# A change to a kernel

A Trainium2 kernel in raw Bass. Each change is traced through the code before it is run; then its result is given, and at the end why.

## The reference

~~~python
import numpy as np
import jax
import jax.numpy as jnp
def _softmax(x, axis=-1):
    return jax.nn.softmax(x, axis=axis)
def _gelu(x):
    return jax.nn.gelu(x, approximate=True)
def _silu(x):
    return jax.nn.silu(x)
def _sigmoid(x):
    return jax.nn.sigmoid(x)
def _layernorm(x, axis=-1, eps=1e-5):
    m = jnp.mean(x, axis=axis, keepdims=True)
    v = jnp.var(x, axis=axis, keepdims=True)
    return (x - m) / jnp.sqrt(v + eps)
def _scatter_add(tgt, idx, src, axis=0):
    return tgt.at[idx].add(src)
def _segment_sum(src, seg, n):
    return jax.ops.segment_sum(src, seg, n)
kernel_name = 'mk_adj_resnorm_d1_adj_256_f7d502'
def setup_inputs(seed: int = 0):
    np.random.seed(seed)
    _w = jnp.asarray
    def _rec_inputs():
        import jax
        import jax.numpy as jnp
        _gk = jax.random.key(seed)
        x = -0.0005146 + 1 * jax.random.normal(jax.random.fold_in(_gk, 1), (8, 2048, 256), jnp.float32)
        _a = jax.random.bernoulli(jax.random.fold_in(_gk, 2), 0.00195312, (8, 2048, 2048))
        adj = _a.astype(jnp.int32)
        return x, adj
    x, adj = _rec_inputs()
    def _L0_gnn_setup():
        import jax, jax.numpy as jnp
        import numpy as np
        B, N, C, OUT, S = (4, 2048, 256, 256, 25)
        DENSITY = 0.008
        key = jax.random.key(seed)
        kA, kX, kW = jax.random.split(key, 3)
        A = jax.random.bernoulli(kA, DENSITY, (B, N, N)).astype(jnp.int32)
        X = jax.random.normal(kX, (B, N, C), dtype=jnp.float32)
        W = jax.random.normal(kW, (2 * C, OUT), dtype=jnp.float32) * np.float32(1.0 / np.sqrt(2 * C))
        b = jnp.zeros((OUT,), dtype=jnp.float32)
        return {'A': A, 'X': X, 'W': W, 'b': b}
    _L0_gnn_all = _L0_gnn_setup()
    _L0_gnn_in = {k: v for k, v in _L0_gnn_all.items() if k in ('W', 'b', )}
    del _L0_gnn_all
    return {
        "x": x,
        "adj": adj,
        "L0_gnn_W": _L0_gnn_in["W"],
        "L0_gnn_b": _L0_gnn_in["b"],
    }
def reference(x, adj, L0_gnn_W, L0_gnn_b):
    import jax
    import jax.numpy as jnp
    def _L0_gnn_ref(A, X, W, b):
        import jax, jax.numpy as jnp
        import numpy as np
        B, N, C, OUT, S = (4, 2048, 256, 256, 25)
        DENSITY = 0.008
        mask = A != 0
        neg_inf = jnp.float32(-jnp.inf)
        pri = -jnp.arange(N, dtype=jnp.float32)
        scores = jnp.where(mask, pri, neg_inf)
        vals, idx = jax.lax.top_k(scores, S)
        valid = vals > neg_inf
        feats = jax.vmap(lambda x, i: x[i])(X, idx)
        feats = jnp.where(valid[..., None], feats, neg_inf)
        agg = feats.max(axis=2)
        degree = mask.sum(axis=-1)
        agg = jnp.where((degree <= S)[..., None], jnp.maximum(agg, 0.0), agg)
        h = jnp.concatenate([X, agg], axis=-1)
        out = jax.nn.relu(jnp.einsum('bnf,fo->bno', h, W) + b)
        return out
    x = _layernorm(x + _L0_gnn_ref(adj, x, L0_gnn_W, L0_gnn_b), axis=-1)
    return x
_drawn_inputs = setup_inputs
def setup_inputs(seed=0):
    import zlib
    import numpy as np
    out = dict(_drawn_inputs(seed))
    spreads = {'L0_gnn_b': (0.0, 0.1)}
    factors = {}
    for name, (base, spread) in spreads.items():
        noise = np.random.default_rng([zlib.crc32(name.encode()), seed]).standard_normal(out[name].shape)
        drawn = base * np.exp(spread * noise) if base else spread * noise
        out[name] = jnp.asarray(drawn.astype(out[name].dtype))
    for name, factor in factors.items():
        out[name] = (out[name] * factor).astype(out[name].dtype)
    return out
~~~

## The kernel

This version passes the check below. Parts that the changes do not touch are left out, as marked.

~~~python
from contextlib import ExitStack
import concourse.bass as bass
from concourse import mybir
P = 128
ALU = mybir.AluOpType
ACT = mybir.ActivationFunctionType
AX_X = mybir.AxisListType.X
BF16 = mybir.dt.bfloat16
F16 = mybir.dt.float16
F32 = mybir.dt.float32
I32 = mybir.dt.int32
U32 = mybir.dt.uint32
S = 25
SLOTS = 6
WORD = 16
QUARTERS = 4
PARTS = 3
UNROLL = 4
RANKS = 32
RING = 5
EPS = 1e-5
LOWEST = -3.4028234663852886e38
TRANSPOSE, PREFIX, FETCH, EXTRAS, MERGE, PROJECT, NORM, SCALE, STORE = 1, 2, 3, 4, 6, 7, 8, 9, 10
AHEAD = 13
LEAD = 3
WARM = 12
def graph_layer(nc, x, adj, w, b, out):
    B, N, C = x.shape
    TILES = B * N // P
    CHUNKS = N // P
    CPQ = CHUNKS // QUARTERS
    GROUPS = N // WORD
    GPC = P // WORD
    K = 2 * C // P
# ... lines 35 to 38 left out
    with ExitStack() as ctx:
        def sb(name, shape, dt=F32):
            return ctx.enter_context(nc.sbuf_tensor(name, shape, dt))
        def ps(name, shape, dt=F32):
            return ctx.enter_context(nc.psum_tensor(name, shape, dt))
        def sem(name):
            return ctx.enter_context(nc.semaphore(name))
        adj_t = sb("adj_t", [P, 4, N], I32)
# ... lines 47 to 53 stand in the diff
        column = sb("column", [P, 2, 8, WORD])
        found = sb("found", [P, 2, 8, WORD])
        extras = sb("extras", [P, 4, 8])
        valid = sb("valid", [P, 4, 8])
        offset = sb("offset", [P, 2, 8])
        index = sb("index", [P, 4, 8], U32)
        gathered = sb("gathered", [P, 2, SLOTS, C])
        part_max = sb("part_max", [P, 2, QUARTERS, C])
        half_max = sb("half_max", [P, 2, C])
        chunk_max = sb("chunk_max", [P, 4, C])
        merged = sb("merged", [P, 2, C])
        agg = sb("agg", [P, 2, C])
        x_t = sb("x_t", [P, 4, C])
        h_T = sb("h_T", [P, 2, K, P])
        y_t = sb("y_t", [P, 4, C])
        stats = sb("stats", [P, 2, 6])
        mean_var = sb("mean_var", [P, 4, 2])
        std = sb("std", [P, 4])
        rstd = sb("rstd", [P, 4])
        shift = sb("shift", [P, 4])
        out_t = sb("out_t", [P, 2, C])
        x_live = sb("x_live", [P, CHUNKS, PARTS, C], BF16)
        x_next = sb("x_next", [P, CHUNKS, PARTS, C], BF16)
        x_ahead = sb("x_ahead", [P, 4, C])
        x_rest = sb("x_rest", [P, C])
        iota_i = sb("iota_i", [P, P], I32)
        ident_f = sb("ident_f", [P, P])
        ident_b = sb("ident_b", [P, P], BF16)
        first_w = sb("first_w", [P, P], BF16)
        word_i = sb("word_i", [P, GPC], I32)
# ... lines 84 to 94 stand in the diff
        eps_t = sb("eps_t", [P, 1])
        own_i = sb("own_i", [P, UNROLL], I32)
        local_i = sb("local_i", [P, UNROLL], I32)
        own_f = sb("own_f", [P, UNROLL])
        local_f = sb("local_f", [P, UNROLL])
        crowded = sb("crowded", [P, 1])
# ... lines 101 to 106 left out
        floor = sb("floor", [P, 1])
        from_end = sb("from_end", [P, 1])
        mask_ps = ps("mask_ps", [P, 8, P], BF16)
        prefix_ps = ps("prefix_ps", [P, CPQ, P])
        fetch_ps = ps("fetch_ps", [P, 2, CPQ, C])
# ... lines 112 to 122 stand in the diff
        x_landed = [sem(f"x_landed_{r}") for r in range(4)]
        rows_landed = [sem(f"rows_landed_{r}") for r in range(2)]
        out_stored = [sem(f"out_stored_{r}") for r in range(2)]
        signed = sem("signed")
        mask_full = sem("mask_full")
        mask_ready = sem("mask_ready")
        prefix_full = sem("prefix_full")
# ... lines 130 to 136 stand in the diff
        agg_ready = sem("agg_ready")
        h_full = sem("h_full")
        h_ready = sem("h_ready")
        linear_full = sem("linear_full")
        y_ready = sem("y_ready")
        var_ready = sem("var_ready")
        std_ready = sem("std_ready")
# ... lines 144 to 150 stand in the diff
        flag_ready = sem("flag_ready")
        g_desc = sem("g_desc")
        g_adj_landed = sem("g_adj_landed")
        g_x_landed = sem("g_x_landed")
        g_adj_used = sem("g_adj_used")
# ... lines 156 to 161 left out
        g_linear_ready = sem("g_linear_ready")
# ... lines 163 to 169 left out
        def wait(eng, s, value, gate=None):
            if isinstance(value, int):
                if value > 0:
                    eng.wait_ge(s, value)
            else:
                eng.wait_ge(s, value)
                if gate is not None:
                    eng.sem_inc(gate, 1)
        def run_steps(eng, step):
            for s in range(WARM):
                step(s, s % UNROLL)
            with eng.Fori(WARM // UNROLL, TILES // UNROLL) as g:
                for u in range(UNROLL):
                    step(g * UNROLL + u, u)
            for s in range(TILES, TILES + STORE + 1):
                step(s, s % UNROLL)
        def alive(t):
            return not isinstance(t, int) or 0 <= t < TILES
# ... lines 188 to 190 left out
        def landed(eng, sems, t, u, lag, per=16, gate=None):
            ring = len(sems)
            r = (u - lag) % ring
            if isinstance(t, int):
                eng.wait_ge(sems[r], per * (t // ring + 1))
            else:
                wait(eng, sems[r], (t - r) * (per // ring) + per, gate)
        def dram(ap, t):
# ... lines 199 to 212 stand in the diff
            load_adj(0, 0)
            sp.dma_start(w_t[:], w.rearrange("(k p) n -> p k n", p=P)).then_inc(consts_landed, 16)
# ... lines 215 to 230 stand in the diff
                    load_ahead(sp, a, (u + AHEAD + 1) % 4)
                t = s - (PROJECT - 2)
                if alive(t):
                    wait(sp, y_ready, t - 3, sp_gate)
                    r = (u - (PROJECT - 2)) % 4
                    sp.dma_start(x_t[:, r, :], dram(x_tiles, t)).then_inc(x_landed[r], 16)
                t = s - STORE
                if alive(t):
                    wait(sp, out_ready, t + 1, sp_gate)
                    r = (u - STORE) % 2
                    sp.dma_start(dram(out_tiles, t), out_t[:, r, :]).then_inc(out_stored[r], 16)
# ... lines 242 to 252 left out
            with sp.If(flag > 0):
                with sp.Fori(0, TILES) as t:
                    wait(sp, g_adj_used, t + 1, sp_gate)
                    sp.dma_start(adj_t[:, 0, :], dram(adj_tiles, t)).then_inc(g_adj_landed, 16)
                    wait(sp, g_scale_ready, t + 1, sp_gate)
                    sp.dma_start(x_t[:, 0, :], dram(x_tiles, t)).then_inc(g_x_landed, 16)
                    wait(sp, g_out_ready, t + 1, sp_gate)
                    sp.dma_start(dram(out_tiles, t), out_t[:, 0, :]).then_inc(g_out_stored, 16)
                    wait(sp, g_out_stored, 16 * (t + 1), sp_gate)
        @block.gpsimd
        def _(pool):
            chain = [0]
            def done(ins):
                chain[0] += 1
                ins.then_inc(pool_gate, 1)
                pool.wait_ge(pool_gate, chain[0])
# ... lines 269 to 275 stand in the diff
            G.memset(eps_t[:], EPS)
            chain[0] = 2
            pool.wait_ge(pool_gate, 2)
            done(G.affine_select(out=ident_f[:], in_=ident_f[:], compare_op=ALU.not_equal, fill=1.0, base=0,
                                 pattern=[[-1, P]], channel_multiplier=1))
            done(G.iota(iota_i[:], [[1, P]], base=0, channel_multiplier=-1))
            done(G.iota(word_i[:], [[-WORD, GPC]], base=0, channel_multiplier=1))
            done(G.iota(bits[:, 0, 0, :], [[1, WORD]], base=0, channel_multiplier=0))
# ... lines 284 to 328 stand in the diff
            with pool.If(flag > 0):
                G.iota(adj_t[:, 1, :], [[-1, N]], base=N, channel_multiplier=0).then_inc(g_desc, 1)
                G.iota(own_i[:, 0:1], [[0, 1]], base=-P, channel_multiplier=1).then_inc(g_desc, 1)
                with pool.Fori(0, TILES) as t:
                    wait(pool, g_index_ready, t + 1, pool_gate)
                    for j in range(S):
                        wait(pool, g_rows_free, t * S + (j + 1), pool_gate)
                        G.indirect_dma_start(
                            out=gathered[:, 0, j % RING, :], out_offset=None, in_=x_rows[:, :],
                            in_offset=bass.IndirectOffsetOnAxis(ap=g_index[:, j:j + 1], axis=0),
                        ).then_inc(g_row_landed[j % RING], 16)
# ... lines 340 to 345 stand in the diff
                ins.then_inc(dve_chain, 1)
                return count[0]
            def need(n):
                dve.wait_ge(dve_chain, n)
            dve.wait_ge(pool_consts, 1)
            done(V.tensor_copy(ident_b[:], ident_f[:]))
# ... lines 352 to 354 left out
            need(done(V.tensor_scalar(bits[:, 0, 1, :], bits[:, 0, 1, :], GROUPS, None, ALU.bitwise_or)))
            need(done(V.tensor_tensor(bit_of[:], bits[:, 0, 1, :], bits[:, 0, 0, :], ALU.logical_shift_left)))
            done(V.tensor_scalar(place[:], bits[:, 0, 0, :], 1.0, None, ALU.add))
            need(done(V.tensor_copy(group_row[0:1, :], bits[0:1, 1].rearrange("p a b -> p (a b)"))))
            need(done(V.tensor_copy(word_b[:], word_i[:])))
            for j in range(WORD):
# ... lines 361 to 366 stand in the diff
                for q in range(QUARTERS):
                    V.tensor_copy(x_live[:, q * CPQ:(q + 1) * CPQ], x_next[:, q * CPQ:(q + 1) * CPQ]).then_inc(x_copied, 1)
            def step(s, u):
                if u == 0:
                    if count[0]:
                        need(count[0])
                        dve.sem_clear(dve_chain)
                        count[0] = 0
                    need(done(V.tensor_scalar(own_i[:], own_i[:], UNROLL * P, None, ALU.add)))
# ... lines 376 to 474 stand in the diff
            dve.wait_ge(flag_summed, 2)
            V.tensor_scalar(crowded_i[:], words_ps[0:1, 0:1], 0.0, None, ALU.is_gt).then_inc(flag_ready, 1)
# ... lines 477 to 483 stand in the diff
                dve.sem_inc(g_adj_used, 1)
                dve.sem_inc(g_scale_ready, 1)
                dve.sem_inc(g_rows_free, RING)
                with dve.Fori(0, TILES) as t:
                    dve.sem_clear(dve_chain)
                    count[0] = 0
# ... lines 490 to 495 left out
                    dve.sem_inc(g_adj_used, 1)
# ... lines 497 to 506 left out
                    for j in range(S):
# ... lines 508 to 514 left out
                        dve.sem_inc(g_rows_free, 1)
                    dve.sem_inc(g_agg_ready, 1)
# ... lines 517 to 520 left out
                    dve.sem_inc(g_var_ready, 1)
                    wait(dve, g_std_ready, t + 1)
                    need(done(V.reciprocal(rstd[:, 0:1], std[:, 0:1])))
                    need(done(V.scalar_tensor_tensor(shift[:, 0:1], mean_var[:, 0, 0:1], -1.0, rstd[:, 0:1], ALU.mult, ALU.mult)))
                    dve.sem_inc(g_scale_ready, 1)
        @block.tensor
        def _(pe):
            T = nc.tensor
# ... lines 529 to 572 stand in the diff
                        wait(pe, fetch_read, QUARTERS * t + (q - 1), pe_gate)
                        wait(pe, first_ready, QUARTERS * t + (q + 1))
                        for c in range(q * CPQ, (q + 1) * CPQ):
                            for k in range(PARTS):
# ... lines 577 to 588 stand in the diff
            pe.wait_ge(flag_ready, 1)
            flag = pe.value_load(crowded_i[0:1, 0:1], min_val=0, max_val=1)
            with pe.If(flag > 0):
                with pe.Fori(0, TILES) as t:
                    wait(pe, g_x_landed, 16 * (t + 1), pe_gate)
                    wait(pe, g_agg_ready, t + 1, pe_gate)
                    for k in range(K):
                        src = x_t[:, 0, :] if k < K // 2 else agg[:, 0, :]
                        c = (k % (K // 2)) * P
                        last = T.transpose(h_ps[:, k, :], src[:, c:c + P], ident_f[:])
                    last.then_inc(g_transposed, 1)
# ... lines 600 to 636 stand in the diff
                if alive(t):
                    r4 = (u - NORM) % 4
                    wait(act, var_ready, t + 1)
                    A.activation(std[:, r4:r4 + 1], mean_var[:, r4, 1:2], ACT.Sqrt, bias=eps_t[:, 0:1]).then_inc(std_ready, 1)
                t = s - SCALE
                if alive(t):
                    r4, r2 = (u - SCALE) % 4, (u - SCALE) % 2
                    if not isinstance(t, int):
                        wait(act, out_stored[r2], (t - r2) * 8)
                    elif t >= 2:
                        act.wait_ge(out_stored[r2], 16 * (t // 2))
                    wait(act, scale_ready, t + 1)
                    A.activation(out_t[:, r2, :], y_t[:, r4, :], ACT.Identity, bias=shift[:, r4:r4 + 1],
                                 scale=rstd[:, r4:r4 + 1]).then_inc(out_ready, 1)
# ... lines 651 to 683 left out
~~~

## The check

Each version is built for the chip and then run in the instruction-level simulator with its race detector on. The run must end, and the outputs must be finite and agree with the reference within bounds. A version can fail by a data race, a semaphore race, a deadlock, NaN or inf, wrong values, a read of memory that it has not written, or a refusal by the build. The simulator fills memory that was never written with NaN and refuses most reads of bytes that still belong to an earlier tile.

## Change 1, to the kernel above

~~~diff
--- before.py
+++ after.py
@@ -47,7 +47,7 @@
         sign_t = sb("sign_t", [P, 2, N], BF16)
         mask_T = sb("mask_T", [P, 4, CHUNKS, P], BF16)
         first_T = sb("first_T", [P, 4, CHUNKS, P], BF16)
-        extra_T = sb("extra_T", [P, 2, CHUNKS, P], BF16)
+        g_key = sb("g_key", [P, N], F16)
         top_words = sb("top_words", [P, 2, 8], I32)
         group_id = sb("group_id", [P, 2, 8], I32)
         bits = sb("bits", [P, 2, 8, WORD], I32)
@@ -84,11 +84,15 @@
         word_a = sb("word_a", [P, GPC])
         word_b = sb("word_b", [P, GPC])
         word_w = sb("word_w", [P, GPC], BF16)
+        word_less = sb("word_less", [P, GPC], BF16)
         bit_of = sb("bit_of", [P, WORD], I32)
         place = sb("place", [P, WORD])
         group_row = sb("group_row", [1, GROUPS], BF16)
         ones_b = sb("ones_b", [1, P], BF16)
-        ones_f = sb("ones_f", [1, P])
+        ones_b3 = sb("ones_b3", [PARTS, P], BF16)
+        b_split = sb("b_split", [1, PARTS, C], BF16)
+        b_rest = sb("b_rest", [1, C])
+        b_parts = sb("b_parts", [PARTS, C], BF16)
         ones_col = sb("ones_col", [P, 1])
         w_t = sb("w_t", [P, K, C])
         b_row = sb("b_row", [1, C])
@@ -112,11 +116,13 @@
         words_ps = ps("words_ps", [P, 512])
         h_ps = ps("h_ps", [P, K, P])
         consts_landed = sem("consts_landed")
+        bias_spread = sem("bias_spread")
         pool_consts = sem("pool_consts")
         dve_consts = sem("dve_consts")
         sp_gate = sem("sp_gate")
         pool_gate = sem("pool_gate")
         dve_gate = sem("dve_gate")
+        act_gate = sem("act_gate")
         pe_gate = sem("pe_gate")
         adj_landed = [sem(f"adj_landed_{r}") for r in range(4)]
         ahead_landed = [sem(f"ahead_landed_{r}") for r in range(4)]
@@ -130,7 +136,6 @@
         first_ready = sem("first_ready")
         fetch_full = sem("fetch_full")
         fetch_read = sem("fetch_read")
-        extra_ready = sem("extra_ready")
         words_full = sem("words_full")
         words_read = sem("words_read")
         index_ready = sem("index_ready")
@@ -144,7 +149,9 @@
         scale_ready = sem("scale_ready")
         out_ready = sem("out_ready")
         split_done = sem("split_done")
-        split_chain = sem("split_chain")
+        high_ready = sem("high_ready")
+        rest_ready = sem("rest_ready")
+        mid_ready = sem("mid_ready")
         x_copied = sem("x_copied")
         dve_chain = sem("dve_chain")
         flag_summed = sem("flag_summed")
@@ -199,14 +206,18 @@
             if isinstance(t, int):
                 return ap[t]
             return ap[bass.ds(t, 1), :, :].rearrange("a p m -> (a p) m")
+        def part_of(a, k):
+            if isinstance(a, int):
+                return x_next[:, a % CHUNKS, k, :]
+            return x_next[:, bass.ds(a & (CHUNKS - 1), 1), k, :].rearrange("p a f -> p (a f)")
         def load_ahead(sp, a, r):
             t = a % TILES if isinstance(a, int) else a & (TILES - 1)
-            wait(sp, split_done, a - 3, sp_gate)
+            wait(sp, rest_ready, a - 3, sp_gate)
             sp.dma_start(x_ahead[:, r, :], dram(x_tiles, t)).then_inc(ahead_landed[r], 16)
         @block.sync
         def _(sp):
             def load_adj(t, r):
-                wait(sp, signed, t - 3, sp_gate)
+                wait(sp, signed, QUARTERS * (t - 3), sp_gate)
                 sp.dma_start(adj_t[:, r, :], dram(adj_tiles, t)).then_inc(adj_landed[r], 16)
             for a in range(4):
                 load_ahead(sp, a, a)
@@ -215,16 +226,13 @@
             sp.dma_start(b_row[:], b.rearrange("(a n) -> a n", a=1)).then_inc(consts_landed, 16)
             for t in range(1, LEAD):
                 load_adj(t, t)
+            sp.wait_ge(dve_consts, 1)
+            sp.dma_start(b_parts[:], b_split[:]).then_inc(bias_spread, 16)
             for a in range(4, AHEAD + 1):
                 load_ahead(sp, a, a % 4)
             def step(s, u):
-                if isinstance(s, int) and s >= TILES:
-                    pass
-                else:
-                    if not (isinstance(s, int) and s + LEAD >= TILES):
-                        pass
                 t = s + LEAD
-                if alive(t) and not isinstance(t, int) or isinstance(t, int) and t < TILES:
+                if alive(t):
                     load_adj(t, (u + LEAD) % 4)
                 a = s + AHEAD + 1
                 if not isinstance(s, int) or s < TILES:
@@ -269,7 +277,7 @@
             G = nc.gpsimd
             G.memset(ident_f[:], 0.0).then_inc(pool_gate, 1)
             G.memset(word_a[:], 0.0).then_inc(pool_gate, 1)
-            G.memset(ones_f[:], 1.0)
+            G.memset(ones_b3[:], 1.0)
             G.memset(ones_b[:], 1.0)
             G.memset(ones_col[:], 1.0)
             G.memset(crowded[:], 0.0)
@@ -284,45 +292,33 @@
             done(G.iota(bits[:, 1, :, :], [[1, GROUPS]], base=0, channel_multiplier=0))
             done(G.iota(own_i[:], [[P, UNROLL]], base=-2 * UNROLL * P, channel_multiplier=1))
             G.drain().then_inc(pool_consts, 1)
-            split = [0]
-            def split_chunk(a, u):
-                r = (u + AHEAD) % 4 if u is not None else None
-                if u is None:
-                    r = a % 4
-                c = a % CHUNKS if isinstance(a, int) else a & (CHUNKS - 1)
-                dst = x_next[:, c] if isinstance(c, int) else x_next[:, bass.ds(c, 1)].rearrange("p a k f -> p (a k) f")
-                if isinstance(a, int):
-                    pool.wait_ge(ahead_landed[r], 16 * (a // 4 + 1))
-                    wait(pool, x_copied, a // CHUNKS * QUARTERS)
-                else:
-                    wait(pool, ahead_landed[r], (a - r) * 4 + 16, pool_gate)
-                    wait(pool, x_copied, (a >> 4) * QUARTERS, pool_gate)
-                pool.sem_clear(split_chain)
-                src = x_ahead[:, r, :]
-                G.tensor_copy(dst[:, 0, :], src).then_inc(split_chain, 1)
-                pool.wait_ge(split_chain, 1)
-                G.tensor_tensor(x_rest[:], src, dst[:, 0, :], ALU.subtract).then_inc(split_chain, 1)
-                pool.wait_ge(split_chain, 2)
-                G.tensor_copy(dst[:, 1, :], x_rest[:]).then_inc(split_chain, 1)
-                pool.wait_ge(split_chain, 3)
-                G.tensor_tensor(dst[:, 2, :], x_rest[:], dst[:, 1, :], ALU.subtract).then_inc(split_chain, 1)
-                pool.wait_ge(split_chain, 4)
-                pool.sem_inc(split_done, 1)
+            def rest_of(a, r):
+                wait(pool, split_done, a, pool_gate)
+                wait(pool, high_ready, a + 1, pool_gate)
+                G.tensor_tensor(x_rest[:], x_ahead[:, r, :], part_of(a, 0), ALU.subtract).then_inc(rest_ready, 1)
+            def low_of(a):
+                wait(pool, mid_ready, a + 1, pool_gate)
+                G.tensor_tensor(part_of(a, 2), x_rest[:], part_of(a, 1), ALU.subtract).then_inc(split_done, 1)
             for a in range(AHEAD):
-                split_chunk(a, None)
+                rest_of(a, a % 4)
+                low_of(a)
             def step(s, u):
                 if not isinstance(s, int) or s < TILES:
-                    split_chunk(s + AHEAD, u)
+                    rest_of(s + AHEAD, (u + AHEAD) % 4)
                 t = s - EXTRAS
                 if alive(t):
                     wait(pool, index_ready, t + 1, pool_gate)
                     wait(pool, agg_ready, t - 1, pool_gate)
                     r = (u - EXTRAS) % 2
                     for j in range(SLOTS):
+                        if j == SLOTS // 2 and (not isinstance(s, int) or s < TILES):
+                            low_of(s + AHEAD)
                         G.indirect_dma_start(
                             out=gathered[:, r, j, :], out_offset=None, in_=x_rows[:, :],
                             in_offset=bass.IndirectOffsetOnAxis(ap=index[:, (u - EXTRAS) % 4, j:j + 1], axis=0),
                         ).then_inc(rows_landed[r], 16)
+                elif not isinstance(s, int) or s < TILES:
+                    low_of(s + AHEAD)
             run_steps(pool, step)
             pool.wait_ge(flag_ready, 1)
             flag = pool.value_load(crowded_i[0:1, 0:1], min_val=0, max_val=1)
@@ -340,6 +336,7 @@
         @block.vector
         def _(dve):
             V = nc.vector
+            linear = h_ps.ap().rearrange("p k n -> p (k n)")[:, 0:C]
             count = [0]
             def done(ins):
                 count[0] += 1
@@ -361,6 +358,12 @@
                 need(done(V.tensor_scalar(column[:, 0, 0, 0:GPC], word_b[:], float(j), float(GROUPS << j), ALU.is_equal, ALU.mult)))
                 need(done(V.tensor_tensor(word_a[:], word_a[:], column[:, 0, 0, 0:GPC], ALU.add)))
             need(done(V.tensor_copy(word_w[:], word_a[:])))
+            need(done(V.tensor_scalar(word_less[:], word_a[:], -1.0, None, ALU.mult)))
+            dve.wait_ge(consts_landed, 32)
+            need(done(V.tensor_copy(b_split[:, 0, :], b_row[:])))
+            need(done(V.tensor_tensor(b_rest[:], b_row[:], b_split[:, 0, :], ALU.subtract)))
+            need(done(V.tensor_copy(b_split[:, 1, :], b_rest[:])))
+            need(done(V.tensor_tensor(b_split[:, 2, :], b_rest[:], b_split[:, 1, :], ALU.subtract)))
             dve.sem_inc(dve_consts, 1)
             def copy_features(t):
                 wait(dve, split_done, t + CHUNKS, dve_gate)
@@ -376,99 +379,98 @@
                     done(V.tensor_copy(own_f[:], own_i[:]))
                     need(done(V.tensor_scalar(local_i[:], own_i[:], N - 1, None, ALU.bitwise_and)))
                     need(done(V.tensor_scalar(local_f[:], local_i[:], 1.0, None, ALU.add)))
-                t = s - NORM
-                if alive(t):
-                    r4, r2 = (u - NORM) % 4, (u - NORM) % 2
-                    wait(dve, scale_ready, t - 3) if False else None
-                    wait(dve, out_ready, t - 3, dve_gate)
-                    wait(dve, linear_full, t + 1)
-                    n = done(V.scalar_tensor_tensor(y_t[:, r4, :], h_ps.ap().rearrange("p k n -> p (k n)")[:, 0:C], 0.0,
-                                                    x_t[:, r4, :], ALU.max, ALU.add))
-                    need(n)
-                    dve.sem_inc(y_ready, 1)
-                    need(done(V.bn_stats(stats[:, r2, :], y_t[:, r4, :])))
-                    V.bn_aggr(mean_var[:, r4, :], stats[:, r2, :]).then_inc(var_ready, 1)
-                t = s - FETCH
-                if alive(t):
-                    r4, r2 = (u - FETCH) % 4, (u - FETCH) % 2
-                    wait(dve, words_full, t - 1, dve_gate)
-                    wait(dve, first_ready, QUARTERS * (t + 1))
-                    V.tensor_tensor(extra_T[:, r2], mask_T[:, r4], first_T[:, r4], ALU.subtract).then_inc(extra_ready, 1)
-                    if u == FETCH % UNROLL:
-                        if isinstance(t, int):
-                            if t % CHUNKS == 0:
-                                copy_features(t)
+                fetch, words, merge, norm, scale = s - FETCH, s - EXTRAS, s - MERGE, s - NORM, s - SCALE
+                f4, e4, e2, m4, m2 = (u - FETCH) % 4, (u - EXTRAS) % 4, (u - EXTRAS) % 2, (u - MERGE) % 4, (u - MERGE) % 2
+                n4, n2, s4 = (u - NORM) % 4, (u - NORM) % 2, (u - SCALE) % 4
+                f2 = (u - FETCH) % 2
+                step_of = {}
+                def quarter_max(q):
+                    if alive(fetch):
+                        wait(dve, fetch_full, QUARTERS * fetch + (q + 1))
+                        V.tensor_reduce(part_max[:, f2, q, :], fetch_ps[:, q % 2].rearrange("p c f -> p f c"),
+                                        AX_X, ALU.max).then_inc(fetch_read, 1)
+                def merge_slot(j):
+                    if alive(merge):
+                        if j == 0:
+                            landed(dve, rows_landed, merge, u, MERGE, per=16 * SLOTS)
                         else:
-                            with dve.If((t & (CHUNKS - 1)) == 0):
-                                copy_features(t)
-                t = s - EXTRAS
-                if alive(t):
-                    r4, r2 = (u - EXTRAS) % 4, (u - EXTRAS) % 2
-                    wait(dve, words_full, t + 1, dve_gate)
-                    n = done(V.max(top_words[:, r2, :], words_ps[:, 0:GROUPS]))
-                    need(n)
-                    dve.sem_inc(words_read, 1)
-                    n1 = done(V.tensor_scalar(group_id[:, r2, :], top_words[:, r2, :], GROUPS - 1, None, ALU.bitwise_and))
-                    n2 = done(V.tensor_tensor(bits[:, r2], top_words[:, r2, :].unsqueeze(2).to_broadcast([P, 8, WORD]),
+                            need(step_of["merge", j - 1])
+                        have = chunk_max[:, m4, :] if j == 0 else merged[:, (j - 1) % 2, :]
+                        to = agg[:, m2, :] if j == SLOTS - 1 else merged[:, j % 2, :]
+                        ins = V.scalar_tensor_tensor(to, gathered[:, m2, j, :], valid[:, m4, j:j + 1], have, ALU.mult, ALU.max)
+                        if j == SLOTS - 1:
+                            ins.then_inc(agg_ready, 1)
+                        else:
+                            step_of["merge", j] = done(ins)
+                if u == FETCH % UNROLL and alive(fetch):
+                    if not isinstance(fetch, int):
+                        with dve.If((fetch & (CHUNKS - 1)) == 0):
+                            copy_features(fetch)
+                    elif fetch % CHUNKS == 0:
+                        copy_features(fetch)
+                quarter_max(0)
+                if alive(words):
+                    wait(dve, words_full, words + 1, dve_gate)
+                    V.max(top_words[:, e2, :], words_ps[:, 0:GROUPS]).then_inc(words_read, 1)
+                merge_slot(0)
+                if alive(words):
+                    wait(dve, words_read, words + 1)
+                    a = done(V.tensor_scalar(group_id[:, e2, :], top_words[:, e2, :], GROUPS - 1, None, ALU.bitwise_and))
+                    b_ = done(V.tensor_tensor(bits[:, e2], top_words[:, e2, :].unsqueeze(2).to_broadcast([P, 8, WORD]),
                                               bit_of[:].unsqueeze(1).to_broadcast([P, 8, WORD]), ALU.bitwise_and))
-                    need(n1)
-                    n3 = done(V.scalar_tensor_tensor(column[:, r2], group_id[:, r2, :].unsqueeze(2).to_broadcast([P, 8, WORD]),
+                    need(a)
+                    c_ = done(V.scalar_tensor_tensor(column[:, e2], group_id[:, e2, :].unsqueeze(2).to_broadcast([P, 8, WORD]),
                                                      float(WORD), place[:].unsqueeze(1).to_broadcast([P, 8, WORD]),
                                                      ALU.mult, ALU.add))
-                    need(n3)
-                    n4 = done(V.scalar_tensor_tensor(found[:, r2], bits[:, r2], 0.0, column[:, r2], ALU.is_gt, ALU.mult))
-                    need(n4)
-                    n5 = done(V.max(extras[:, r4, :], found[:, r2].rearrange("p a b -> p (a b)")))
-                    need(n5)
-                    done(V.tensor_tensor(crowded[:], crowded[:], extras[:, r4, SLOTS:SLOTS + 1], ALU.max))
-                    col = (u - EXTRAS) % UNROLL
-                    need(done(V.tensor_scalar(valid[:, r4, :], extras[:, r4, :], 0.0, None, ALU.is_gt)))
-                    need(done(V.scalar_tensor_tensor(offset[:, r2, :], extras[:, r4, :], local_f[:, col:col + 1],
-                                                     valid[:, r4, :], ALU.subtract, ALU.mult)))
-                    V.tensor_scalar(index[:, r4, :], offset[:, r2, :], own_f[:, col:col + 1], None, ALU.add).then_inc(index_ready, 1)
-                t = s - FETCH
-                if alive(t):
-                    r4, r2 = (u - FETCH) % 4, (u - FETCH) % 2
-                    for q in range(QUARTERS):
-                        wait(dve, fetch_full, QUARTERS * t + (q + 1))
-                        n = done(V.tensor_reduce(part_max[:, r2, q, :], fetch_ps[:, q % 2].rearrange("p c f -> p f c"),
-                                                 AX_X, ALU.max))
-                        need(n)
-                        dve.sem_inc(fetch_read, 1)
-                    need(done(V.scalar_tensor_tensor(half_max[:], part_max[:, r2, 0:2, :], 0.0, part_max[:, r2, 2:4, :],
-                                                     ALU.max, ALU.max)))
-                    done(V.tensor_tensor(chunk_max[:, r4, :], half_max[:, 0, :], half_max[:, 1, :], ALU.max))
-                t = s - MERGE
-                if alive(t):
-                    r4, r2 = (u - MERGE) % 4, (u - MERGE) % 2
-                    wait(dve, h_full, t - 1, dve_gate)
-                    landed(dve, rows_landed, t, u, MERGE, per=16 * SLOTS, gate=dve_gate)
-                    have = chunk_max[:, r4, :]
-                    for j in range(SLOTS):
-                        to = agg[:, r2, :] if j == SLOTS - 1 else merged[:, j % 2, :]
-                        n = done(V.scalar_tensor_tensor(to, gathered[:, r2, j, :], valid[:, r4, j:j + 1], have, ALU.mult, ALU.max))
-                        need(n)
-                        have = to
-                    dve.sem_inc(agg_ready, 1)
-                t = s - SCALE
-                if alive(t):
-                    r4 = (u - SCALE) % 4
-                    wait(dve, std_ready, t + 1)
-                    need(done(V.reciprocal(rstd[:, r4:r4 + 1], std[:, r4:r4 + 1])))
-                    V.scalar_tensor_tensor(shift[:, r4:r4 + 1], mean_var[:, r4, 0:1], -1.0, rstd[:, r4:r4 + 1],
+                merge_slot(1)
+                quarter_max(1)
+                if alive(words):
+                    need(c_)
+                    d_ = done(V.scalar_tensor_tensor(found[:, e2], bits[:, e2], 0.0, column[:, e2], ALU.is_gt, ALU.mult))
+                merge_slot(2)
+                if alive(words):
+                    need(d_)
+                    e_ = done(V.max(extras[:, e4, :], found[:, e2].rearrange("p a b -> p (a b)")))
+                if alive(norm):
+                    wait(dve, linear_full, norm + 1)
+                    V.scalar_tensor_tensor(y_t[:, n4, :], linear, 0.0, x_t[:, n4, :], ALU.max, ALU.add).then_inc(y_ready, 1)
+                if alive(words):
+                    need(e_)
+                    f_ = done(V.tensor_scalar(valid[:, e4, :], extras[:, e4, :], 0.0, None, ALU.is_gt))
+                    done(V.tensor_tensor(crowded[:], crowded[:], extras[:, e4, SLOTS:SLOTS + 1], ALU.max))
+                merge_slot(3)
+                if alive(words):
+                    need(f_)
+                    g_ = done(V.scalar_tensor_tensor(offset[:, e2, :], extras[:, e4, :], local_f[:, u:u + 1],
+                                                     valid[:, e4, :], ALU.subtract, ALU.mult))
+                quarter_max(2)
+                if alive(words):
+                    need(g_)
+                    V.tensor_scalar(index[:, e4, :], offset[:, e2, :], own_f[:, u:u + 1], None, ALU.add).then_inc(index_ready, 1)
+                merge_slot(4)
+                if alive(norm):
+                    wait(dve, y_ready, norm + 1)
+                    h_ = done(V.bn_stats(stats[:, n2, :], y_t[:, n4, :]))
+                merge_slot(5)
+                if alive(scale):
+                    wait(dve, std_ready, scale + 1)
+                    i_ = done(V.reciprocal(rstd[:, s4:s4 + 1], std[:, s4:s4 + 1]))
+                if alive(norm):
+                    need(h_)
+                    V.bn_aggr(mean_var[:, n4, :], stats[:, n2, :]).then_inc(var_ready, 1)
+                quarter_max(3)
+                if alive(scale):
+                    need(i_)
+                    V.scalar_tensor_tensor(shift[:, s4:s4 + 1], mean_var[:, s4, 0:1], -1.0, rstd[:, s4:s4 + 1],
                                            ALU.mult, ALU.mult).then_inc(scale_ready, 1)
-            for s in range(EXTRAS):
-                step_u = s % UNROLL
-                step(s, step_u)
-            for s in range(EXTRAS, WARM):
-                step(s, s % UNROLL)
-            with dve.Fori(WARM // UNROLL, TILES // UNROLL) as g:
-                for u in range(UNROLL):
-                    step(g * UNROLL + u, u)
-            for s in range(TILES, TILES + STORE + 1):
-                step(s, s % UNROLL)
+                if alive(fetch):
+                    wait(dve, fetch_read, QUARTERS * (fetch + 1))
+                    j_ = done(V.scalar_tensor_tensor(half_max[:], part_max[:, f2, 0:2, :], 0.0, part_max[:, f2, 2:4, :],
+                                                     ALU.max, ALU.max))
+                    need(j_)
+                    done(V.tensor_tensor(chunk_max[:, f4, :], half_max[:, 0, :], half_max[:, 1, :], ALU.max))
+            run_steps(dve, step)
             need(count[0])
-            dve.sem_inc(flag_ready, 0) if False else None
             dve.sem_clear(dve_chain)
             count[0] = 0
             dve.sem_inc(flag_summed, 1)
@@ -477,7 +479,7 @@
             dve.wait_ge(flag_ready, 1)
             flag = dve.value_load(crowded_i[0:1, 0:1], min_val=0, max_val=1)
             with dve.If(flag > 0):
-                key = extra_T[:, 0].rearrange("p c n -> p (c n)").bitcast(F16)
+                key = g_key[:]
                 own, local = own_i[:, 0:1], local_i[:, 0:1]
                 dve.wait_ge(g_desc, 2)
                 need(done(V.tensor_copy(descending[:], adj_t[:, 1, :])))
@@ -529,44 +531,20 @@
             pe.wait_ge(pool_consts, 1)
             pe.wait_ge(dve_consts, 1)
             pe.wait_ge(consts_landed, 32)
+            pe.wait_ge(bias_spread, 16)
             linear = h_ps.ap().rearrange("p k n -> p (k n)")[:, 0:C]
             def step(s, u):
                 t = s - EXTRAS
                 if alive(t):
-                    r2 = (u - EXTRAS) % 2
-                    wait(pe, words_read, t, pe_gate)
-                    wait(pe, extra_ready, t + 1)
+                    r4 = (u - EXTRAS) % 4
+                    wait(pe, words_read, t)
                     for c in range(CHUNKS):
-                        T.matmul(words_ps[:, c * GPC:(c + 1) * GPC], extra_T[:, r2, c, :], word_w[:], start=(c == 0), stop=False,
-                                 skip_group_check=True)
+                        word = words_ps[:, c * GPC:(c + 1) * GPC]
+                        T.matmul(word, mask_T[:, r4, c, :], word_w[:], start=(c == 0), stop=False, skip_group_check=True)
+                        T.matmul(word, first_T[:, r4, c, :], word_less[:], start=False, stop=False, skip_group_check=True)
                     T.matmul(words_ps[:, 0:GROUPS], ones_b[0:1, :], group_row[0:1, :], start=False, stop=True,
                              skip_group_check=True).then_inc(words_full, 1)
-                t = s - PROJECT
-                if alive(t):
-                    r4, r2 = (u - PROJECT) % 4, (u - PROJECT) % 2
-                    landed(pe, x_landed, t, u, PROJECT, gate=pe_gate)
-                    wait(pe, y_ready, t, pe_gate)
-                    wait(pe, agg_ready, t + 1, pe_gate)
-                    for k in range(K):
-                        src = x_t[:, r4, :] if k < K // 2 else agg[:, r2, :]
-                        c = (k % (K // 2)) * P
-                        last = T.transpose(h_ps[:, k, :], src[:, c:c + P], ident_f[:])
-                    last.then_inc(h_full, 1)
                 for q in range(QUARTERS):
-                    t = s - TRANSPOSE
-                    if alive(t):
-                        if q == 0:
-                            wait(pe, signed, t + 1, pe_gate)
-                        wait(pe, mask_ready, QUARTERS * t + q, pe_gate)
-                        for c in range(q * CPQ, (q + 1) * CPQ):
-                            last = T.transpose(mask_ps[:, c - q * CPQ, :], sign_t[:, (u - TRANSPOSE) % 2, c * P:(c + 1) * P], ident_b[:])
-                        last.then_inc(mask_full, 1)
-                    t = s - PREFIX
-                    if alive(t):
-                        wait(pe, first_ready, QUARTERS * t + q, pe_gate)
-                        wait(pe, mask_ready, QUARTERS * t + (q + 1))
-                        T.matmul(prefix_ps[:], first_w[:], mask_T[:, (u - PREFIX) % 4, q * CPQ:(q + 1) * CPQ, :],
-                                 start=True, stop=True).then_inc(prefix_full, 1)
                     t = s - FETCH
                     if alive(t):
                         wait(pe, x_copied, (t // CHUNKS if isinstance(t, int) else (t >> 4)) * QUARTERS + (q + 1), pe_gate)
@@ -577,12 +555,35 @@
                                 last = T.matmul(fetch_ps[:, q % 2, c - q * CPQ, :], first_T[:, (u - FETCH) % 4, c, :],
                                                 x_live[:, c, k, :], start=(k == 0), stop=(k == PARTS - 1))
                         last.then_inc(fetch_full, 1)
+                    t = s - TRANSPOSE
+                    if alive(t):
+                        wait(pe, signed, QUARTERS * t + (q + 1), pe_gate)
+                        wait(pe, mask_ready, QUARTERS * t + q)
+                        for c in range(q * CPQ, (q + 1) * CPQ):
+                            last = T.transpose(mask_ps[:, c - q * CPQ, :], sign_t[:, (u - TRANSPOSE) % 2, c * P:(c + 1) * P], ident_b[:])
+                        last.then_inc(mask_full, 1)
+                    t = s - PREFIX
+                    if alive(t):
+                        wait(pe, first_ready, QUARTERS * t + q, pe_gate)
+                        wait(pe, mask_ready, QUARTERS * t + (q + 1))
+                        T.matmul(prefix_ps[:], first_w[:], mask_T[:, (u - PREFIX) % 4, q * CPQ:(q + 1) * CPQ, :],
+                                 start=True, stop=True).then_inc(prefix_full, 1)
                     t = s - PROJECT
+                    if alive(t) and q == 0:
+                        r4, r2 = (u - PROJECT) % 4, (u - PROJECT) % 2
+                        landed(pe, x_landed, t, u, PROJECT, gate=pe_gate)
+                        wait(pe, y_ready, t, pe_gate)
+                        wait(pe, agg_ready, t + 1, pe_gate)
+                        for k in range(K):
+                            src = x_t[:, r4, :] if k < K // 2 else agg[:, r2, :]
+                            c = (k % (K // 2)) * P
+                            last = T.transpose(h_ps[:, k, :], src[:, c:c + P], ident_f[:])
+                        last.then_inc(h_full, 1)
                     if alive(t) and q == 2:
                         wait(pe, h_ready, t + 1, pe_gate)
                         for k in range(K):
                             T.matmul(linear, h_T[:, (u - PROJECT) % 2, k, :], w_t[:, k, :], start=(k == 0), stop=False)
-                        T.matmul(linear, ones_f[0:1, :], b_row[0:1, :], start=False, stop=True).then_inc(linear_full, 1)
+                        T.matmul(linear, ones_b3[:], b_parts[:], start=False, stop=True).then_inc(linear_full, 1)
             run_steps(pe, step)
             pe.wait_ge(flag_summed, 1)
             T.matmul(words_ps[0:1, 0:1], crowded[:, 0:1], ones_col[:, 0:1], start=True, stop=True).then_inc(flag_summed, 1)
@@ -600,37 +601,50 @@
                     wait(pe, g_h_ready, t + 1, pe_gate)
                     for k in range(K):
                         T.matmul(linear, h_T[:, 0, k, :], w_t[:, k, :], start=(k == 0), stop=False)
-                    T.matmul(linear, ones_f[0:1, :], b_row[0:1, :], start=False, stop=True).then_inc(g_linear_ready, 1)
+                    T.matmul(linear, ones_b3[:], b_parts[:], start=False, stop=True).then_inc(g_linear_ready, 1)
         @block.scalar
         def _(act):
             A = nc.scalar
             act.wait_ge(pool_consts, 1)
             linear = h_ps.ap().rearrange("p k n -> p (k n)")[:, 0:C]
+            def high_of(a, r):
+                landed(act, ahead_landed, a, r, 0, gate=act_gate)
+                wait(act, x_copied, (a // CHUNKS if isinstance(a, int) else (a >> 4)) * QUARTERS, act_gate)
+                A.copy(part_of(a, 0), x_ahead[:, r, :]).then_inc(high_ready, 1)
+            def mid_of(a):
+                wait(act, rest_ready, a + 1, act_gate)
+                A.copy(part_of(a, 1), x_rest[:]).then_inc(mid_ready, 1)
+            for a in range(AHEAD):
+                high_of(a, a % 4)
+                mid_of(a)
             def step(s, u):
-                t = s
-                if alive(t):
-                    r = u % 4
-                    wait(act, mask_full, QUARTERS * (t - 1))
-                    landed(act, adj_landed, t, u, 0)
-                    A.activation(sign_t[:, u % 2, :], adj_t[:, r, :], ACT.Sign).then_inc(signed, 1)
                 for q in range(QUARTERS):
+                    t = s
+                    if alive(t):
+                        if q == 0:
+                            wait(act, mask_full, QUARTERS * (t - 1), act_gate)
+                            landed(act, adj_landed, t, u, 0)
+                        part = slice(q * (N // QUARTERS), (q + 1) * (N // QUARTERS))
+                        A.activation(sign_t[:, u % 2, part], adj_t[:, u % 4, part], ACT.Sign).then_inc(signed, 1)
+                    if not isinstance(s, int) or s < TILES:
+                        if q == 0:
+                            high_of(s + AHEAD, (u + AHEAD) % 4)
+                        if q == 2:
+                            mid_of(s + AHEAD)
                     t = s - TRANSPOSE
                     if alive(t):
                         if q == 0:
-                            wait(act, extra_ready, t - 3)
+                            wait(act, words_full, t - 3, act_gate)
                         wait(act, mask_full, QUARTERS * t + (q + 1))
                         A.activation(mask_T[:, (u - TRANSPOSE) % 4, q * CPQ:(q + 1) * CPQ, :], mask_ps[:, 0:CPQ, :],
                                      ACT.Abs).then_inc(mask_ready, 1)
                     t = s - PREFIX
                     if alive(t):
-                        if q == 0:
-                            wait(act, fetch_full, QUARTERS * (t - 3))
                         wait(act, prefix_full, QUARTERS * t + (q + 1))
                         A.activation(first_T[:, (u - PREFIX) % 4, q * CPQ:(q + 1) * CPQ, :], prefix_ps[:],
                                      ACT.Relu).then_inc(first_ready, 1)
                     t = s - PROJECT
-                    if alive(t) and q == 0:
-                        wait(act, linear_full, t - 1)
+                    if alive(t) and q == 1:
                         wait(act, h_full, t + 1)
                         A.copy(h_T[:, (u - PROJECT) % 2], h_ps[:]).then_inc(h_ready, 1)
                 t = s - NORM
~~~

### Trace

1. The diff, hunk by hunk.
- `extra_T` goes; `g_key` [P, N] F16 comes.
- `word_less`, `ones_b3`, `b_split`, `b_rest` and `b_parts` come; `ones_f` goes.
- Semaphores: `bias_spread`, `act_gate`, `high_ready`, `rest_ready` and `mid_ready` come; `extra_ready` and `split_chain` go.
- SP: `load_ahead` waits on `rest_ready`, `load_adj` on `QUARTERS * (t - 3)`, and a DMA fills `b_parts`.
- Pool: the split is shared with Scalar through `rest_of`/`low_of` and `high_of`/`mid_of`.
- Vector: the bias split is added and the whole step is interleaved; the chain is counted through `done`/`need`.
- PE: the words matmuls read `mask_T` and `first_T`; transposes follow fetch; the bias is a three-row matmul.
- Scalar: Sign runs in quarters, and the ring waits change.

2. Space. Out: 8192 B (`extra_T`) and 512 B (`ones_f`). In: 4096, 16, 256, 1536, 1024 and 512 B, which is 7440 B. The total per partition shrinks.

3. Are `mask_T` and `first_T` held long enough? Words of tile t run at step t+4. Scalar writes `mask_T` tile t after `wait(act, words_full, t - 3, act_gate)`, so words of t-4 are finished. `first_T` tile s-2 replaces tile s-6; the same step has waited for `words_full` ≥ s-4, which covers tile s-5. The fetch of s-6 was issued on PE at step s-3, before the words of s-5, and matmuls complete in program order. At s = TILES+1 the transpose is dead, but the previous step's wait gave ≥ s-5, which covers tile s-6. The removed `fetch_full` wait is made good.

4. Are the word values still exact? Weights reach 128<<15 = 2^22, powers of two in bf16, and a word sums below 2^23. Only c == 0 has start; later chunks find clear bits and overwrite, and the `word_less` matmul then adds. One group per bank, so the zero-region rule in the Trainium skill's PSUM page is kept.

5. Split pipeline. `x_rest` is rewritten after `split_done` ≥ a, meaning that low(a-1) is finished, and mid(a-1) came before it. `x_ahead` slot a%4 is reloaded after `rest_ready` ≥ a-3; rest(a-4) follows high(a-4), so both readers are finished. At a=16 (step 3) Scalar waits for `x_copied` ≥ 4; Vector copies at its step 3 after `split_done` ≥ 16, reached by chunk 15 in step 2. No cycle.

6. Start-up order. Vector waits `consts_landed` 32; SP has issued both constant loads before it waits on `dve_consts`. PE waits `bias_spread` 16. The DMA goes from `b_split[:]` [1,3,256] to `b_parts[:]` [3,256]: equal element count, unequal rank. Whether the builder accepts that cannot be settled from the printed lines; it stays a small risk.

7. `agg` lost its `h_full` wait. Merge of tile s-6 overwrites the slot of tile s-8 in `merge_slot(5)`. Ahead of it stands `wait(dve, linear_full, norm + 1)` with norm = s-8, and that linear follows the transposes of s-8. Closed for every live merge.

8. Now the chain semaphore of Vector. At u == 0:
`if count[0]: need(count[0])`, then `dve.sem_clear(dve_chain)`, then `count[0] = 0`.
`count` is a Python number. Inside `Fori` the body is traced once, so the u=0 `need` holds the count left by unrolled steps 8 to 11, for every trip. Is that the count that a loop trip leaves?

9. Count the `done` calls. u == 0 prologue: own_i, own_f, local_i, local_f = 4. Per full step:
- words: a, b_, c_, d_, e_, f_, crowded, g_ = 8;
- merge slots 0 to 4 = 5;
- norm `h_` = 1;
- scale `i_` = 1;
- fetch `j_` and `chunk_max` = 2.

That is 17. `copy_features` shows increments of `x_copied` only, so it adds none.
At s=8: words 4, merge 2, norm 0 and fetch 5 are alive, but scale = 8-9 = -1 is not. Step 8 gives 16 and steps 9 to 11 give 51. Total 4+16+51 = 71.
A loop trip, s = 12..15 and on: 4 + 4·17 = 72.

10. First trip (g=3): `need(71)` meets exactly 71 increments, and the clear is ordered. Its u=0..3 then issue 72 counted instructions. The tail at u=3 is `j_` as number 71, `need(j_)`, then `done(V.tensor_tensor(chunk_max...))` as number 72, with no `need` behind it.
Second trip (g=4, s=16): `need(71)` is already met, since `need(j_)` was the same wait. `sem_clear` therefore follows with number 72 possibly still in flight. It works on 256 columns of fp32, hundreds of nanoseconds, while the clear is sequencer work. The Trainium skill's PSUM page says that sequencer-only instructions wait only for dispatch of earlier engine instructions, not their completion.

11. Does something else order number 72 before the clear? Between them lie only the end of the body and the loop edge; no other wait on Vector work appears. Other engines increment nothing on `chunk_max`. The replaced code had the same shortage of one for scale, but its last counted instruction was `need(done(V.reciprocal(...)))`, placed after everything else counted, so all increments had landed before the clear. The rearrangement moves an unwaited `done` to the tail, and thus exposes the short count.

12. Consequence. The late increment lands after the clear, so the chain runs one ahead: `need(done(own_i ...))` with value 1 can be met by number 72 rather than by the own_i update. The later reads of `own_i` and `local_i` could then also be stale, but the clear that is not ordered with an increment comes earlier. Unrolled boundaries are sound: s=4 and s=8 use exact counts, and s=TILES uses the loop's 72.

13. Remaining places. `merge_slot(0)` reads `chunk_max` made three steps before, with many needs between. `index` slot reuse is four tiles apart and its DMAs were awaited through `rows_landed`. Quarter 3's `fetch_read` is awaited before `half_max`. PE's words need `first_ready`, already awaited by the fetch one step earlier.

14. Weighing. The mismatch 71 against 72 is fixed by the code and met at the second loop trip on any schedule; the DMA shape in step 6 is only an unproved doubt. The expected first failure is the clear of `dve_chain` racing with the increment of the `chunk_max` instruction: a semaphore race.

Verdict before the run: it fails with a semaphore race (chance of passing: 7 in 100).

### Result

The version deadlocked.

~~~text
DeadlockException: Deadlock detected!
simulate(): machine quiescent with 29 timeline(s) still parked — deadlock:
  core 0 I-123: parked on SemWait { wait: SyncWait { sync_type: semaphore, id: 125, ant_name: Some("signed"), wait_mode: sem_ge_imm, wait_value: Some(36), wait_reg: None }, receive_overhead_ns: 0 }
  core 0 I-1543: parked on SemWait { wait: SyncWait { sync_type: semaphore, id: 130, ant_name: Some("fetch_full"), wait_mode: sem_ge_imm, wait_value: Some(22), wait_reg: None }, receive_overhead_ns: 7 }
  core 0 I-3285: parked on SemWait { wait: SyncWait { sync_type: semaphore, id: 139, ant_name: Some("y_ready"), wait_mode: sem_ge_imm, wait_value: Some(1), wait_reg: None }, receive_overhead_ns: 12 }
[cut]
~~~

## Trying a fix

The message is cut and names no engines; its values fit three waits. Vector, step 8: `quarter_max(1)` needs `fetch_full` 4·5+2 = 22. PE, step 8: project tile 1 needs `y_ready` 1. SP, step 9: adjacency tile 12 needs `signed` 36, a follower. `y_ready` 1 comes from norm tile 0, which the change puts behind `quarter_max(1)`; PE issues fetch quarter 1 only after the project block, now under `q == 0`. That is a cycle. The repair puts fetch quarter 1 ahead of the `y_ready` wait; `q == 1` does so and leaves Vector's interleave alone. Separately, steps 9 to 11 hold: a loop trip makes 72 chain increments, its first line waits for 71, and the last `done` needs its own `need` before the clear.

~~~diff
--- before.py
+++ after.py
@@ -469,5 +469,5 @@
                                                      ALU.max, ALU.max))
                     need(j_)
-                    done(V.tensor_tensor(chunk_max[:, f4, :], half_max[:, 0, :], half_max[:, 1, :], ALU.max))
+                    need(done(V.tensor_tensor(chunk_max[:, f4, :], half_max[:, 0, :], half_max[:, 1, :], ALU.max)))
             run_steps(dve, step)
             need(count[0])
@@ -570,5 +570,5 @@
                                  start=True, stop=True).then_inc(prefix_full, 1)
                     t = s - PROJECT
-                    if alive(t) and q == 0:
+                    if alive(t) and q == 1:
                         r4, r2 = (u - PROJECT) % 4, (u - PROJECT) % 2
                         landed(pe, x_landed, t, u, PROJECT, gate=pe_gate)
~~~

Fetch quarter 1 now precedes the project wait, so Vector reaches `y_ready`. Scalar asks for `h_full` in its quarter 1 after the mask and prefix work that PE issues earlier in that quarter, and `h_ready` still comes before PE's quarter 2 bias group. The added `need` orders all 72 increments before the clear. No space or count changes. The remaining risk is a race or a second cycle, among the many removed waits, that the early deadlock hid. Chance of passing: 81 in 100.

The patched version passed the check.

The pass confirms that the cycle is gone and `b_parts` is accepted; the patched version was not run on a chip. The `q == 1` line cures the fault, giving up the project block's place in quarter 0. Moving norm's `y_t` instruction ahead of `quarter_max(1)` is another place to mend. No run tested the added `need` alone. It waits in every step with a live fetch, though only the clear at `u == 0` requires it.

## Why change 1 failed

The rule comes from the code: each stream stops at its own unmet wait, and nothing behind that wait is issued. A chip would hang as well, since no other instruction supplies these increments.

Before the change the project block stood even earlier, ahead of PE's quarter loop. Norm stood ahead of every fetch wait in Vector's step and waited only for `out_ready` of an older tile and for a linear from PE's previous step, so its increment never depended on a fetch of the same step.

The trace in hindsight. No step walked PE's new quarter order against Vector's new step order. Step 5 concluded "No cycle" after testing only the split. Step 7 quoted `wait(dve, linear_full, norm + 1)` to protect `agg`, without asking whether Vector could get there. Writing out step 8 for both engines would have shown the cycle.

Step 14 ranked the `dve_chain` clear first, but that needs the second loop trip, while the deadlock lies in the unrolled steps below `WARM = 12`. The count in step 9 holds, so the clear could run before the last `chunk_max` increment. No run shows that race by itself; the patched version closes it with a `need`.

The doubt that step 6 left open about `b_parts[:]` from `b_split[:]` came to nothing, since the patched version leaves that DMA untouched and passes.

To carry over. When a change reorders work inside a step on two engines that wait on each other, write both orders side by side, starting with the first step where every stage involved is alive. From each wait go to the increment that it needs, then to the waits that stand ahead of that increment in its own stream, through further engines if need be. An increment may stand behind another wait, as long as the chain never leads back to the wait it started from.
